# A change to a kernel

A Trainium2 kernel in raw Bass. Each change is traced through the code before it is run; then its result is given, and at the end why.

## The inputs

From the reference program:

~~~python
kernel_name = 'mk_perceiver_d2_seqx_r4_64f019'
~~~

The reference program's inputs, by name, type and shape:

~~~text
x: float32 [16, 64, 256]
ctx_1024: float32 [16, 256, 256]
mask_BxS2_ik0: int32 [16, 256]
L0_xattn_ln_l_w: float32 [256]
L0_xattn_ln_l_b: float32 [256]
L0_xattn_ln_c_w: float32 [256]
L0_xattn_ln_c_b: float32 [256]
L0_xattn_Wq: float32 [256, 1024]
L0_xattn_Wkv: float32 [256, 2048]
L0_xattn_Wo: float32 [1024, 256]
L0_xattn_bo: float32 [256]
L0_attn_wq: float32 [256, 64]
L0_attn_bq: float32 [64]
L0_attn_wqc: float32 [64, 128]
L0_attn_bqc: float32 [128]
L0_attn_wqr: float32 [256, 128]
L0_attn_bqr: float32 [128]
L0_attn_wkv: float32 [256, 64]
L0_attn_bkv: float32 [64]
L0_attn_wkr: float32 [256, 128]
L0_attn_bkr: float32 [128]
L0_attn_wkc: float32 [64, 128]
L0_attn_bkc: float32 [128]
L0_attn_wv: float32 [64, 256]
L0_attn_bv: float32 [256]
L0_attn_wo: float32 [256, 256]
L0_attn_bo: float32 [256]
L0_ffn_ln1_g: float32 [256]
L0_ffn_ln1_b: float32 [256]
L0_ffn_ln2_g: float32 [256]
L0_ffn_ln2_b: float32 [256]
L0_ffn_Wq: float32 [256, 256]
L0_ffn_Wk: float32 [256, 256]
L0_ffn_Wv: float32 [256, 256]
L0_ffn_Wo: float32 [256, 256]
L0_ffn_Wg: float32 [256, 8]
L0_ffn_W1: float32 [8, 256, 1024]
L0_ffn_b1: float32 [8, 1024]
L0_ffn_W2: float32 [8, 1024, 256]
L0_ffn_b2: float32 [8, 256]
L1_xattn_Wq: float32 [256, 256]
L1_xattn_bq: float32 [256]
L1_xattn_Wk: float32 [256, 256]
L1_xattn_bk: float32 [256]
L1_xattn_Wv: float32 [256, 256]
L1_xattn_bv: float32 [256]
L1_xattn_Wo: float32 [256, 256]
L1_xattn_bo: float32 [256]
L1_attn_W_Q: float32 [256, 256]
L1_attn_W_K: float32 [256, 256]
L1_attn_W_V: float32 [256, 256]
L1_attn_W_O: float32 [256, 256]
L1_ffn_k0: bool [512, 1024]
L1_ffn_k1: bool [1024, 1024]
L1_ffn_k2: bool [1024, 256]
L1_ffn_s0: float32 []
L1_ffn_s1: float32 []
L1_ffn_s2: float32 []
~~~

## The kernel

This version passes the check below. Parts that the changes do not touch are left out, as marked.

~~~python
from contextlib import ExitStack
import numpy as np
import concourse.bass as bass
from concourse import mybir
F32 = mybir.dt.float32
F32R = mybir.dt.float32r
BF16 = mybir.dt.bfloat16
U8 = mybir.dt.uint8
U32 = mybir.dt.uint32
I32 = mybir.dt.int32
ALU = mybir.AluOpType
ACT = mybir.ActivationFunctionType
AX_X = mybir.AxisListType.X
P = 128
B, N, D, S = 16, 64, 256, 256
T = B * N // P
KD = D // P
H = 16
INNER = 1024
VW = 66
XVW = 18
# ... lines 22 to 36 left out
def build(nc, a, out):
    with ExitStack() as ctx:
# ... lines 39 to 47 left out
        ps = ctx.enter_context(nc.psum_tensor("ps", [P, 8, 512], F32))
# ... lines 49 to 117 left out
        before = sb("before", [P, P], BF16)
        ones = sb("ones", [P, P], BF16)
# ... lines 120 to 124 left out
        class X0:
            cin = sb("x0cin", [P, 2, 4, D])
            cn = sb("x0cn", [P, 4, D])
            lat = sb("x0lat", [P, D])
# ... lines 129 to 135 left out
            v = sb("x0v", [P, 4, H, VW])
# ... lines 137 to 150 left out
        class SB:
            hT = sb("sa_hT", [P, KD, P])
# ... lines 153 to 156 left out
            v = [sb(f"sa_v{i}", [P, H, XVW]) for i in range(3)]
# ... lines 158 to 161 left out
            rinv = sb("sa_rinv", [P, H])
# ... lines 163 to 202 left out
        class X1:
# ... lines 204 to 209 left out
            v = [sb(f"x1v{i}", [P, 4, H, XVW]) for i in range(2)]
# ... lines 211 to 213 left out
            rinv = sb("x1rinv", [P, H])
# ... lines 215 to 267 left out
        ROW_BASE = {k: i * T for i, k in enumerate(("mla", "ffn", "moe", "x1", "attn", "mlp"))}
        LEAD = 5
        ITEMS = [("mla", _t) for _t in range(LEAD)]
        for _t in range(LEAD, T):
            ITEMS += [("ffn", _t - LEAD), ("mla", _t)]
        LAST_MLA = len(ITEMS) - 1
        ITEMS += [("ffn", _t) for _t in range(T - LEAD, T)] + [("attn", _t) for _t in range(T)]
        SPANS = ((0, 2 * T), (2 * T, 3 * T))
        NEXT = {"mla": "ffn", "ffn": "moe", "attn": "mlp"}
        def is_mla(n):
            return 0 <= n < len(ITEMS) and ITEMS[n][0] == "mla"
        def mla_pair(n):
            return is_mla(n) and is_mla(n + 1)
        def is_ffn(n):
            return 0 <= n < len(ITEMS) and ITEMS[n][0] == "ffn"
        def routed(span, n):
            return span == 0 and n < 2 * T and is_ffn(n)
        ROWS = {(k, _t): n * T + _t for k, n in (("mla", 0), ("mlp", 5)) for _t in range(T)}
# ... lines 286 to 292 stand in the diff
        for _n in range(-2, 2 * T + 2):
            _order += [_n + 3] * (_n + 3 < 2 * T) + [("moe", _n - 2)] * (is_ffn(_n - 2) and _n - 2 < 2 * T)
        ROW_APPLIED = {k: i + 1 for i, k in enumerate(_order)}
        ROW_APPLIED.update({2 * T + _t: 4 * T + _t + 1 for _t in range(T)})
        def row_statistics(dve, src, s, idx):
            dve.wait_ge(rn_rstd, idx + 1)
            dve.sem_inc(dve_go, 1)
            nc.vector.bn_stats(rn_st[:, s, :], src).then_inc(rn_stats, 1)
# ... lines 301 to 327 left out
        class Ring:
            def __init__(self, banks, fills, by_dve, fill, by_act_sem, by_dve_sem, more_by_dve=()):
                self.banks, self.fills, self.fill = banks, fills, fill
# ... lines 331 to 338 left out
            def wait_emptied(self, eng, t, k):
                eng.wait_ge(*self.emptied[self.at[t, k]])
            def wait_filled(self, eng, t, k):
                eng.wait_ge(self.fill, self.at[t, k] + 1)
            def wait_free(self, pe, t, k):
                n = self.at[t, k] - len(self.banks)
                if n >= 0:
                    pe.wait_ge(*self.emptied[n])
        class SA:
            fill = sem("sa_fill")
# ... lines 349 to 361 left out
            exp = sem("sa_exp")
# ... lines 363 to 365 left out
        class C0:
            fill, by_act, by_dve = SA.fill, SA.by_act, SA.by_dve
# ... lines 368 to 372 left out
            ones = sem("c0_ones")
            scores = sem("c0_scores")
            exp = sem("c0_exp")
            clip = sem("c0_clip")
            pv = sem("c0_pv")
# ... lines 378 to 381 left out
        FILLS = [(("x0", 0), k) for k in ("cT0", "cT1", "lat", "q0", "q1") + tuple(f"K{i}" for i in range(4)) + tuple(f"A{g}{par}" for g in range(4) for par in range(2))]
        for t in range(T):
            nxt = t + 1 < T
            FILLS += [(("x0", t), f"v{i}") for i in range(2 * (t > 0), 4)]
            FILLS += [(("x0", t + 1), k) for k in ("cT0", "cT1", "lat") if nxt]
            FILLS += [(("x0", t), f"v{i}") for i in range(4, 8)]
            if nxt:
                FILLS += [(("x0", t + 1), k) for k in ("q0", "q1", "A00", "A01")] + [(("x0", t), "T0")]
                FILLS += [(("x0", t + 1), k) for k in ("A10", "A11", "v0", "A20", "A21")] + [(("x0", t), "T1")]
                FILLS += [(("x0", t + 1), k) for k in ("v1", "A30", "A31")] + [(("x0", t), "y")]
            else:
# ... lines 393 to 406 stand in the diff
            for _n in range(_lo - (0 if _lo else 1), _hi + (1 if _lo else 4)):
                def _at(m, *kinds):
                    return [(m, k) for k in kinds if _lo <= m < _hi]
                def _routed(m, k):
                    return [(m, k)] if routed(_lo, m) else []
                FILLS += _at(_n, "neg")
                FILLS += _at(_n + 2, *(("lat", "rope", "qkc") if is_mla(_n + 2) else ("k", "q"))) + _at(_n - 1, "pv")
                _early = mla_pair(_n + 2)
                FILLS += _routed(_n - 3, "router") + _at(_n + 2, "v") + _at(_n + 3, "hT") * _early + _at(_n - 1, "T", "y")
                FILLS += _at(_n + 3, "hT") * (not _early) + _routed(_n - 2, "mT") + _routed(_n - 3, "rank")
        _more = [(n, "v") for n, (k, _) in enumerate(ITEMS) if k == "mla"] + [(n, k) for n, k in FILLS if k[0] == "A"]
        _more += [(("x1", t), k) for t in range(T) for k in ("cT0", "q", "k1")]
        RS = Ring([ps[:, i, :] for i in range(4)], FILLS, ("cT1", "q1", "K1", "K3", "v1", "v3", "v5", "v7", "T1", "rope", "k", "pv", "y", "router", "rank"),
                  SA.fill, SA.by_act, SA.by_dve, _more)
# ... lines 421 to 423 left out
        def wait_emptied(eng, t, k):
            RS.wait_emptied(eng, ("x0", t), k)
# ... lines 426 to 429 left out
        S_BANK, PV_BANK = (4, 5), 6
        def pe_x0(pe):
            g = X0
            def fill_cT(t, i):
# ... lines 434 to 439 left out
                last.then_inc(C0.fill, 1)
            def fill_lat(t):
                wait_bank(pe, t, "lat")
                dst = bank_of(t, "lat")
                for i in range(KD):
                    last = nc.tensor.transpose(dst[:, i * P:i * P + P], g.lat[:, i * P:i * P + P], ident)
                last.then_inc(C0.fill, 1)
            def fill_q(t, i):
                if i == 0:
                    if t == 0:
                        pe.wait_ge(ld["x0q"], 16)
                    wait_emptied(pe, t, "lat")
# ... lines 452 to 458 left out
                last.then_inc(C0.fill, 1)
            def fill_K(i):
# ... lines 461 to 468 left out
                last.then_inc(C0.fill, 1)
            def fill_A(t, gr):
# ... lines 471 to 480 left out
                for j in range(4):
                    for par in range(2):
# ... lines 483 to 485 left out
                        if j == 3:
                            last.then_inc(C0.fill, 1)
            def fill_v(t, i):
                tok, half = i // 2, i % 2
                if i == 0:
                    pe.wait_ge(C0.cT_lo, t + 1)
                    if t == 0:
                        pe.wait_ge(C0.w_lo, KD)
                wait_bank(pe, t, f"v{i}")
                dst = bank_of(t, f"v{i}")
                hi, lo = g.cT_hi[t % 2], g.cT_lo[t % 2]
                for k in range(KD):
                    for n, (m, w) in enumerate(((hi, g.wv_hi), (hi, g.wv_lo), (lo, g.wv_hi))):
                        last = nc.tensor.matmul(dst, m[:, k, tok * P:tok * P + P], w[:, k, half * 512:half * 512 + 512],
                                                start=(k == 0 and n == 0), stop=(k == KD - 1 and n == 2))
                last.then_inc(C0.fill, 1)
            def scores(t, u):
# ... lines 503 to 506 left out
                if 8 * t + u > 1:
                    pe.wait_ge(C0.exp, 8 * t + u - 1)
# ... lines 509 to 515 left out
            def values(t, pg):
# ... lines 517 to 520 left out
                if pg == 0:
                    if t == 0:
                        pe.wait_ge(C0.ones, 1)
# ... lines 524 to 531 left out
                last.then_inc(C0.pv, 1)
            def fill_T(t, pg):
# ... lines 534 to 538 left out
                last.then_inc(C0.fill, 1)
            def fill_y(t):
                if t == 0:
                    pe.wait_ge(ld["x0o"], 16)
                wait_emptied(pe, t, "T0")
                wait_emptied(pe, t, "T1")
                wait_bank(pe, t, "y")
                for k in range(8):
                    last = nc.tensor.matmul(bank_of(t, "y")[:, 0:D], g.attT[:, k, :], g.wo[:, k, :], start=(k == 0), stop=(k == 7))
                last.then_inc(C0.fill, 1)
# ... lines 549 to 557 left out
            for t in range(T):
                nxt = t + 1 < T
                for i in range(4):
                    if t == 0 or i > 1:
                        fill_v(t, i)
# ... lines 563 to 567 left out
                for i in range(4, 8):
                    fill_v(t, i)
# ... lines 570 to 572 left out
                if nxt:
# ... lines 574 to 579 left out
                    fill_v(t + 1, 0)
                    fill_A(t + 1, 2)
                    fill_T(t, 1)
                    fill_v(t + 1, 1)
                    fill_A(t + 1, 3)
                    fill_y(t)
            return values, fill_T, fill_y
        def act_x0(act):
            g = X0
            def cT(t):
                wait_filled(act, t, "cT0")
                nc.scalar.activation(g.cT[:, 0, :], bank_of(t, "cT0"), ACT.Identity, bias=vec("ln_c_b", 0), scale=vec("ln_c_w", 0)).then_inc(C0.by_act, 1)
            def lat(t):
                wait_filled(act, t, "lat")
                for i in range(KD):
                    last = nc.scalar.activation(g.latT[:, i, :], bank_of(t, "lat")[:, i * P:i * P + P], ACT.Identity,
# ... lines 596 to 609 left out
            def v(t, i):
                wait_filled(act, t, f"v{i}")
                nc.scalar.activation(g.v[:, i // 2, 0:8, 0:64], bank_of(t, f"v{i}").rearrange("p (h d) -> p h d", h=8), ACT.Copy).then_inc(C0.by_act, 1)
            def exp(t, u):
                act.wait_ge(C0.scores, 8 * t + u + 1)
                nc.scalar.activation(g.pT[:, u, :], ps[:, S_BANK[u % 2], :], ACT.Exp, scale=64.0 ** -0.5).then_inc(C0.exp, 1)
# ... lines 616 to 619 left out
            lat(0)
# ... lines 621 to 628 left out
            for t in range(T):
# ... lines 630 to 632 left out
                exp(t, 0)
                exp(t, 1)
                v(t, 2)
                exp(t, 2)
                exp(t, 3)
                if nxt:
                    cT(t + 1)
                    lat(t + 1)
                v(t, 4)
                exp(t, 4)
                exp(t, 5)
                v(t, 6)
                exp(t, 6)
                exp(t, 7)
# ... lines 647 to 665 left out
        def dve_x0(dve):
            g = X0
            def norm(t, part):
                xt = x[:, t, :]
                srcs = [g.cin[:, t % 2, k, :] for k in range(4)] + [xt]
                dsts = [g.cn[:, k, :] for k in range(4)] + [g.lat[:, :]]
# ... lines 672 to 676 left out
                elif part == 2:
                    if t > 0:
                        wait_filled(dve, t - 1, "lat")
                    ln_apply(dve, srcs, dsts, 2 * t)
                    dve.wait_ge(ln_done, 2 * t + 1)
                    ln_statistics(dve, [g.lat[:, :]], 2 * t + 1)
                else:
                    ln_apply(dve, [g.lat[:, :]], [g.lat[:, :]], 2 * t + 1)
            def cT(t):
                wait_filled(dve, t, "cT1")
                nc.vector.tensor_scalar(g.cT[:, 1, :], bank_of(t, "cT1"), vec("ln_c_w", 1), vec("ln_c_b", 1), ALU.mult, ALU.add).then_inc(C0.by_dve, 1)
                wait_emptied(dve, t, "cT0")
                wait_emptied(dve, t, "cT1")
# ... lines 690 to 705 left out
            def v(t, i):
                wait_filled(dve, t, f"v{i}")
                nc.vector.tensor_copy(g.v[:, i // 2, 8:16, 0:64], bank_of(t, f"v{i}").rearrange("p (h d) -> p h d", h=8)).then_inc(C0.by_dve, 1)
            def attend(t, pg):
                n = 2 * t + pg
                dve.wait_ge(C0.pv, n + 1)
                pv = ps[:, PV_BANK:PV_BANK + 2, 0:4 * VW].rearrange("p a (j d) -> p a j d", j=4)
                nc.vector.reciprocal(g.rinv[:, :, :], pv[:, :, :, 64]).then_inc(C0.rinv, 1)
                dve.wait_ge(C0.rinv, n + 1)
                nc.vector.tensor_tensor(g.att[:, 4 * pg:4 * pg + 4, :].rearrange("p j (a d) -> p a j d", a=2), pv[:, :, :, 0:64],
                                        g.rinv[:, :, :].rearrange("p a (j o) -> p a j o", o=1).broadcast_to((P, 2, 4, 64)), ALU.mult).then_inc(C0.att, 1)
# ... lines 717 to 719 left out
            def residual(t):
                xt = x[:, t, :]
                wait_filled(dve, t, "y")
                nc.vector.tensor_tensor(xt, bank_of(t, "y")[:, 0:D], xt, ALU.add).then_inc(C0.by_dve, 1)
                wait_emptied(dve, t, "y")
                nc.vector.tensor_tensor(xt, xt, rows[:, 0, :], ALU.add).then_inc(C0.x_done, 1)
                dve.wait_ge(C0.x_done, t + 1)
                row_statistics(dve, xt, t % 2, ROW_BASE["mla"] + t)
# ... lines 728 to 730 left out
            nc.vector.memset(g.v[:, :, :, 64:VW], 1.0).then_inc(C0.ones, 1)
# ... lines 732 to 743 left out
            for t in range(T):
# ... lines 745 to 760 left out
                attend(t, 0)
                if nxt:
                    q(t + 1)
                    A_lower(t + 1, 0)
                    attend(t, 1)
# ... lines 766 to 770 left out
                    residual(t)
                if t == 1:
                    self_tables(dve)
            return attend, attT, residual
        def pool_x0(pool):
            g = X0
            low, high = float(np.exp(np.float32(-11.0))), float(np.exp(np.float32(11.0)))
            def clip(t, u):
                pool.wait_ge(C0.exp, 8 * t + u + 1)
# ... lines 780 to 784 left out
            nc.gpsimd.memset(ones[:, :], 1.0).then_inc(pool_setup, 1)
            pool.wait_ge(pool_setup, 6)
            nc.gpsimd.affine_select(before[:, :], ones[:, :], [[1, P]], ALU.is_ge, 0.0, base=-1, channel_multiplier=-1).then_inc(pool_setup, 1)
# ... lines 788 to 795 left out
        class C1:
            fill, by_act, by_dve = SA.fill, SA.by_act, SA.by_dve
            w_hi = sem("c1_w_hi")
            w_lo = sem("c1_w_lo")
            ones = sem("c1_ones")
# ... lines 801 to 806 left out
            exp = sem("c1_exp")
            rinv = sem("c1_rinv")
            y_add = sem("c1_y_add")
            x_done = sem("c1_x_done")
        class R1:
            def bank(t, k):
                return RS.bank(("x1", t), k)
            def wait_emptied(eng, t, k):
                RS.wait_emptied(eng, ("x1", t), k)
            def wait_filled(eng, t, k):
                RS.wait_filled(eng, ("x1", t), k)
            def wait_free(pe, t, k):
                RS.wait_free(pe, ("x1", t), k)
        Q1 = ps[:, 4:8, :]
        def pe_x1(pe):
            g = X1
            def fill_cT(t, i):
# ... lines 824 to 828 left out
                last.then_inc(C1.fill, 1)
            def fill_lat(t):
                pe.wait_ge(rn_done, ROW_BASE["x1"] + t + 1)
                R1.wait_free(pe, t, "lat")
                for i in range(KD):
                    last = nc.tensor.transpose(R1.bank(t, "lat")[:, i * P:i * P + P], h[:, i * P:i * P + P], ident)
                last.then_inc(C1.fill, 1)
            def fill_q(t):
                R1.wait_emptied(pe, t, "lat")
# ... lines 838 to 842 left out
                last.then_inc(C1.fill, 1)
            def fill_k(t, i):
                if i == 0:
# ... lines 846 to 848 left out
                    R1.wait_emptied(pe, t, "cT0")
                    R1.wait_emptied(pe, t, "cT1")
# ... lines 851 to 855 left out
                last.then_inc(C1.fill, 1)
            def fill_v(t, i):
                R1.wait_free(pe, t, f"v{i}")
                for j in range(2):
                    tok = 2 * i + j
                    for k in range(KD):
                        for n, (m, w) in enumerate(((g.cT_hi, g.w_hi), (g.cT_hi, g.w_lo), (g.cT_lo, g.w_hi))):
                            last = nc.tensor.matmul(R1.bank(t, f"v{i}")[:, j * D:j * D + D], m[:, k, tok * P:tok * P + P], w[:, k, 1, :],
                                                    start=(k == 0 and n == 0), stop=(k == KD - 1 and n == 2))
                last.then_inc(C1.fill, 1)
            def quad_free(t, b, of_exp):
                if of_exp:
                    pe.wait_ge(C1.max, 2 * t + 2) if b == 0 else pe.wait_ge(C1.exp, 4 * t + 2)
                elif b == 1:
                    pe.wait_ge(C1.max, 2 * t + 1)
                elif t > 0:
                    pe.wait_ge(C1.exp, 4 * t)
            def scores(t, b):
                quad_free(t, b, False)
                if b == 0:
                    R1.wait_emptied(pe, t, "q")
                    R1.wait_emptied(pe, t, "k0")
                    R1.wait_emptied(pe, t, "k1")
# ... lines 879 to 889 left out
            def fill_neg(t, b):
                pe.wait_ge(C1.neg, 2 * t + b + 1)
                R1.wait_free(pe, t, f"neg{b}")
                nc.tensor.transpose(R1.bank(t, f"neg{b}")[:, 0:N].bitcast(BF16), g.neg[b][:, :, :].rearrange("p r c -> p (r c)"), identb[:, :]).then_inc(C1.fill, 1)
            def exponents(t, b):
                R1.wait_emptied(pe, t, f"neg{b}")
                quad_free(t, b, True)
                for kt in range(2):
                    keys = slice(b * S + kt * P, b * S + kt * P + P)
                    for hf in range(2):
                        at0 = (2 * kt + hf) * P
                        for r in range(4):
                            nc.tensor.matmul(Q1[:, r, at0:at0 + P], pick_row[32 * r:32 * r + 32, hf, :], g.negT[b][32 * r:32 * r + 32, :],
                                             start=True, stop=False, skip_group_check=True)
                        for r in range(4):
                            last = nc.tensor.matmul(Q1[:, r, at0:at0 + P], g.kT[t % 2][32 * r:32 * r + 32, hf, keys],
# ... lines 906 to 926 stand in the diff
                for i in range(KD):
                    last = nc.tensor.transpose(R1.bank(t, "T")[:, i * P:i * P + P], g.att[:, i * P:i * P + P], ident)
                last.then_inc(C1.fill, 1)
            def fill_y(t):
                R1.wait_emptied(pe, t, "T")
                R1.wait_free(pe, t, "y")
                for k in range(KD):
                    last = nc.tensor.matmul(R1.bank(t, "y")[:, 0:D], g.attT[:, k, :], xw[:, k, 3, :], start=(k == 0), stop=(k == KD - 1))
                last.then_inc(C1.fill, 1)
            def tiles():
                fill_k(0, 0)
                fill_k(0, 1)
                fill_v(0, 0)
                fill_v(0, 1)
                fill_lat(0)
                fill_q(0)
                for t in range(T - 1):
# ... lines 944 to 964 stand in the diff
                return scores, fill_pv, fill_neg, fill_T, exponents, fill_y
            return fill_cT, tiles
        def act_x1(act):
            g = X1
            def cT_upper(t, i):
                R1.wait_filled(act, t, f"cT{i}")
                if t > 0:
                    R1.wait_filled(act, t - 1, "v1")
                nc.scalar.activation(g.cT_hi[:, i, :], R1.bank(t, f"cT{i}"), ACT.Copy).then_inc(C1.cT_hi, 1)
            def lat(t):
                R1.wait_filled(act, t, "lat")
                nc.scalar.activation(g.latT[:, :, :], R1.bank(t, "lat")[:, 0:D], ACT.Copy).then_inc(C1.by_act, 1)
            def k(t):
                R1.wait_filled(act, t, "k0")
                nc.scalar.activation(g.kT[t % 2][:, 0, :], R1.bank(t, "k0"), ACT.Identity, bias=vec("xbk", 0)).then_inc(C1.by_act, 1)
            def v(t):
                R1.wait_filled(act, t, "v0")
                nc.scalar.activation(g.v[t % 2][:, 0:2, :, 0:16], R1.bank(t, "v0").rearrange("p (k h d) -> p k h d", k=2, d=16), ACT.Copy).then_inc(C1.by_act, 1)
# ... lines 983 to 985 left out
            def exps(t, b):
                act.wait_ge(C1.e_ps, 2 * t + b + 1)
                if t > 0:
                    R1.wait_filled(act, t - 1, "pv")
                for kt in range(2):
                    nc.scalar.activation(g.pT[:, b, kt, :, :, :].rearrange("p r f n -> p r (f n)"), Q1[:, :, kt * S:kt * S + S], ACT.Exp,
                                         bias=maskT[:, 2 * t + b, kt:kt + 1], scale=0.25).then_inc(C1.exp, 1)
# ... lines 993 to 997 left out
            def tiles():
                k(0)
                v(0)
                lat(0)
                for t in range(T - 1):
# ... lines 1003 to 1007 left out
                    lat(t + 1)
# ... lines 1009 to 1015 left out
        def dve_x1(dve):
# ... lines 1017 to 1020 left out
            def norm(t):
                if t > 0:
                    R1.wait_filled(dve, t - 1, "lat")
                row_apply(dve, t, x[:, t, :], [h[:, :]], "x1")
# ... lines 1025 to 1033 left out
            def k(t):
                R1.wait_filled(dve, t, "k1")
                nc.vector.tensor_scalar(g.kT[t % 2][:, 1, :], R1.bank(t, "k1"), vec("xbk", 1), None, ALU.add).then_inc(C1.by_dve, 1)
            def v(t):
                R1.wait_filled(dve, t, "v1")
                nc.vector.tensor_copy(g.v[t % 2][:, 2:4, :, 0:16], R1.bank(t, "v1").rearrange("p (k h d) -> p k h d", k=2, d=16)).then_inc(C1.by_dve, 1)
# ... lines 1040 to 1049 left out
            def attend(t):
                R1.wait_filled(dve, t, "pv")
                if t > 0:
                    R1.wait_filled(dve, t - 1, "T")
                pv = R1.bank(t, "pv")[:, 0:H * XVW].rearrange("p (h d) -> p h d", h=H)
                nc.vector.reciprocal(g.rinv[:, :], pv[:, :, 16]).then_inc(C1.rinv, 1)
                dve.wait_ge(C1.rinv, t + 1)
                nc.vector.tensor_tensor(g.att[:, :].rearrange("p (h d) -> p h d", h=H), pv[:, :, 0:16],
                                        g.rinv[:, :].rearrange("p (h o) -> p h o", o=1).broadcast_to((P, H, 16)), ALU.mult).then_inc(C1.by_dve, 1)
            def residual(t):
                xt = x[:, t, :]
                R1.wait_filled(dve, t, "y")
                nc.vector.tensor_tensor(xt, R1.bank(t, "y")[:, 0:D], xt, ALU.add).then_inc(C1.by_dve, 1)
                R1.wait_emptied(dve, t, "y")
                nc.vector.tensor_tensor(xt, xt, rows[:, 2, :], ALU.add).then_inc(C1.x_done, 1)
                dve.wait_ge(C1.x_done, t + 1)
                idx = X1_ROWS["attn", t]
                row_statistics(dve, xt, idx % 2, idx)
            def combine(t):
                moe_combine(dve, t, X1_ROWS["x1", t])
            def tiles():
# ... lines 1071 to 1073 left out
                    last = nc.vector.memset(g.neg[i][:, :, :], 0.0)
                last.then_inc(C1.ones, 1)
                k(0)
                combine(0)
                v(0)
                norm(0)
                q(0)
                combine(1)
# ... lines 1082 to 1099 stand in the diff
        def pool_x1(pool):
            for t in range(4):
                moe_collect(pool, t)
            for phase, t in X1_ROWS:
                row_rstd(pool, t, X1_ROWS[phase, t] % 2, phase, X1_ROWS[phase, t])
                if phase == "x1" and t + 4 < T:
                    moe_collect(pool, t + 4)
        y_at = ctx_views(a["ctx_1024"])
        def pe_self(pe, span, last):
# ... lines 1109 to 1112 left out
            def fill_hT(n):
                pe.wait_ge(rn_done, ROW_APPLIED[n])
                RS.wait_free(pe, n, "hT")
                for k in range(KD):
                    last = nc.tensor.transpose(RS.bank(n, "hT")[:, k * P:k * P + P], h[:, k * P:k * P + P], ident)
                last.then_inc(SA.fill, 1)
            def fill_lat(n):
                RS.wait_emptied(pe, n, "hT")
                RS.wait_free(pe, n, "lat")
                for k in range(KD):
                    last = nc.tensor.matmul(RS.bank(n, "lat")[:, 0:P], w_mla[:, k, 0:P], g.hT[:, k, :], start=(k == 0), stop=(k == 1))
                last.then_inc(SA.fill, 1)
            def fill_rope(n):
                RS.wait_free(pe, n, "rope")
                for i in range(4):
                    for k in range(KD):
                        last = nc.tensor.matmul(RS.bank(n, "rope")[:, i * P:i * P + P], w_mla[:, k, P + i * P:2 * P + i * P], g.hT[:, k, :],
                                                start=(k == 0), stop=(k == 1))
                last.then_inc(SA.fill, 1)
            def fill_qkc(n):
                RS.wait_emptied(pe, n, "lat")
# ... lines 1134 to 1136 left out
                last.then_inc(SA.fill, 1)
            def fill_qk(n, what):
                if what == "k":
                    RS.wait_emptied(pe, n, "hT")
                RS.wait_free(pe, n, what)
                for i in range(KD):
                    for k in range(KD):
                        last = nc.tensor.matmul(RS.bank(n, what)[:, i * P:i * P + P], square(n)[:, k, "qk".index(what), i * P:i * P + P], g.hT[:, k, :],
                                                start=(k == 0), stop=(k == 1))
                last.then_inc(SA.fill, 1)
            def fill_v(n):
                RS.wait_free(pe, n, "v")
                if ITEMS[n][0] == "mla":
                    last = nc.tensor.matmul(RS.bank(n, "v")[:, 0:D], g.cqkvT[:, :], w_mlac[:, 2 * P:2 * P + D], start=True, stop=True)
                else:
                    for k in range(KD):
                        last = nc.tensor.matmul(RS.bank(n, "v")[:, 0:D], g.hT[:, k, :], square(n)[:, k, 2, :], start=(k == 0), stop=(k == 1))
                last.then_inc(SA.fill, 1)
            def scores(n):
                mla = ITEMS[n][0] == "mla"
                if n > lo + 1:
                    pe.wait_ge(SA.exp, n - 1)
                elif n > lo:
                    pe.wait_ge(SA.max, n)
                elif n > 0:
                    pe.wait_ge(C1.exp, 4 * T)
                else:
                    pe.wait_ge(C0.exp, 8 * T)
# ... lines 1165 to 1182 left out
            def fill_neg(n):
                pe.wait_ge(SA.neg, n + 1)
                RS.wait_free(pe, n, "neg")
                nc.tensor.transpose(RS.bank(n, "neg")[:, 0:N].bitcast(BF16), g.neg[:, :, :].rearrange("p r c -> p (r c)"), identb[:, :]).then_inc(SA.fill, 1)
            def exponents(n):
# ... lines 1188 to 1190 left out
                else:
                    pe.wait_ge(SA.exp, n)
# ... lines 1193 to 1207 left out
            def fill_pv(n, hf):
                if hf == 0:
                    pe.wait_ge(SA.exp, n + 1)
                    RS.wait_emptied(pe, n, "v")
                    RS.wait_free(pe, n, "pv")
                for hd in range(8 * hf, 8 * hf + 8):
                    r, par = hd // 2 % 4, hd % 2
                    for b in range(2):
                        rows_b = slice(64 * b, 64 * b + 64)
                        at_p = hf * P + par * N
                        last = nc.tensor.matmul(RS.bank(n, "pv")[rows_b, hd * XVW:hd * XVW + XVW], g.pT[rows_b, r, at_p:at_p + N], g.v[n % 3][rows_b, hd, :],
                                                start=True, stop=True, skip_group_check=True)
                if hf == 1:
                    last.then_inc(SA.fill, 1)
            def fill_T(n):
                RS.wait_emptied(pe, n, "pv")
                RS.wait_free(pe, n, "T")
                for k in range(KD):
                    last = nc.tensor.transpose(RS.bank(n, "T")[:, k * P:k * P + P], g.att[:, k * P:k * P + P], ident)
                last.then_inc(SA.fill, 1)
            def fill_y(n):
                RS.wait_emptied(pe, n, "T")
                RS.wait_free(pe, n, "y")
                for k in range(KD):
                    w = w_mlao[:, k, :] if ITEMS[n][0] == "mla" else square(n)[:, k, 3, :]
                    last = nc.tensor.matmul(RS.bank(n, "y")[:, 0:D], g.attT[:, k, :], w, start=(k == 0), stop=(k == 1))
                last.then_inc(SA.fill, 1)
            def fill_mT(n):
# ... lines 1236 to 1239 left out
                last.then_inc(SA.fill, 1)
            def fill_router(n):
# ... lines 1242 to 1245 left out
                last.then_inc(SA.fill, 1)
            def fill_rank(n):
# ... lines 1248 to 1252 left out
                if t > 0:
                    nc.tensor.matmul(dst[:, 0:E], ones[:, :], picked_to[:, t - 1, :], start=False, stop=True)
                nc.tensor.matmul(dst[:, E:2 * E], ones[:, :], picked_to[:, t, :], start=True, stop=True, skip_group_check=True).then_inc(SA.fill, 1)
            pe.wait_ge(SA.ready, span + 1)
            if span == 0:
# ... lines 1258 to 1263 left out
                fill_hT(lo)
# ... lines 1265 to 1267 left out
                x0_values(T - 1, 1)
                fill_qkc(lo)
                fill_v(lo)
                x0_T(T - 1, 1)
                fill_hT(lo + 1)
                x0_y(T - 1)
            else:
# ... lines 1275 to 1300 stand in the diff
                here, ahead, front, back = lo <= n < hi, lo <= n + 1 < hi, n + 2 < hi, lo <= n - 1 < hi
                if here:
                    fill_neg(n)
                if is_mla(n + 2):
                    fill_lat(n + 2)
                    if ahead:
                        scores(n + 1)
                    fill_rope(n + 2)
                    if back:
                        fill_pv(n - 1, 0)
                    fill_qkc(n + 2)
                    if back:
                        fill_pv(n - 1, 1)
                else:
                    if ahead:
                        scores(n + 1)
                    if front:
                        fill_qk(n + 2, "k")
                    if back:
                        fill_pv(n - 1, 0)
                    if front:
                        fill_qk(n + 2, "q")
                    if back:
                        fill_pv(n - 1, 1)
                if routed(span, n - 3):
                    fill_router(n - 3)
                if front:
                    fill_v(n + 2)
                early = mla_pair(n + 2)
                if early:
                    fill_hT(n + 3)
# ... lines 1332 to 1335 left out
                if back:
                    fill_y(n - 1)
                if not early and n + 3 < hi:
                    fill_hT(n + 3)
# ... lines 1340 to 1343 left out
        def act_self(act, span, last):
            lo, hi = SPANS[span]
            g = SB
            def hT(n):
                RS.wait_filled(act, n, "hT")
                bank = RS.bank(n, "hT")
                if ITEMS[n][0] == "ffn":
                    for k in range(KD):
                        last = nc.scalar.activation(g.hT[:, k, :], bank[:, k * P:k * P + P], ACT.Identity, bias=vec("ln1_b", k), scale=vec("ln1_g", k))
                else:
                    last = nc.scalar.activation(g.hT[:, :, :], bank[:, 0:D].rearrange("p (k n) -> p k n", k=KD), ACT.Copy)
                last.then_inc(SA.by_act, 1)
            def lat(n):
                RS.wait_filled(act, n, "lat")
                nc.scalar.activation(g.cqkvT[:, :], RS.bank(n, "lat")[:, 0:P], ACT.Gelu, bias=vec("bqkv")).then_inc(SA.by_act, 1)
# ... lines 1359 to 1376 left out
            def v(n):
                RS.wait_filled(act, n, "v")
                nc.scalar.activation(g.v[n % 3][:, :, 0:16], RS.bank(n, "v")[:, 0:D].rearrange("p (h d) -> p h d", h=H), ACT.Copy).then_inc(SA.by_act, 1)
# ... lines 1380 to 1382 left out
            def exps(n):
                act.wait_ge(SA.e_ps, n + 1)
                nc.scalar.activation(g.pT[:, :, :], QS[:, :, 0:D], ACT.Exp, scale=0.25).then_inc(SA.exp, 1)
# ... lines 1386 to 1399 left out
            if span == 0:
                act.wait_ge(SA.tables, 2)
                hT(lo)
                last(T - 1)
                lat(lo)
                qkc(lo)
                rope(lo)
                hT(lo + 1)
            else:
                act.wait_ge(pool_setup, 9)
                x1_neg, x1_attT, x1_exps = last
                t = T - 1
                hT(lo)
                x1_neg(t, 0)
                x1_attT(t - 1)
                q(lo)
                x1_neg(t, 1)
                x1_exps(t, 0)
                v(lo)
# ... lines 1419 to 1426 stand in the diff
                if here:
                    neg(n)
                if is_mla(n + 2):
                    lat(n + 2)
                    qkc(n + 2)
                    rope(n + 2)
                    if mla_pair(n + 2):
                        hT(n + 3)
# ... lines 1435 to 1442 left out
                if n + 3 < hi and not mla_pair(n + 2):
                    hT(n + 3)
# ... lines 1445 to 1452 left out
        def dve_self(dve, span, last):
            lo, hi = SPANS[span]
            g = SB
            def norm(n):
                stage, t = ITEMS[n]
                if n > lo:
                    RS.wait_filled(dve, n - 1, "hT")
# ... lines 1460 to 1469 left out
            def v(n):
                RS.wait_filled(dve, n, "v")
                nc.vector.tensor_copy(g.v[n % 3][:, :, 0:16], RS.bank(n, "v")[:, 0:D].rearrange("p (h d) -> p h d", h=H)).then_inc(SA.by_dve, 1)
            def k(n):
                RS.wait_filled(dve, n, "k")
                nc.vector.tensor_copy(g.kT[n % 3][:, :, :], RS.bank(n, "k")[:, 0:D].rearrange("p (k n) -> p k n", k=KD)).then_inc(SA.by_dve, 1)
# ... lines 1476 to 1484 left out
            def attend(n):
                RS.wait_filled(dve, n, "pv")
                if n > lo:
                    RS.wait_filled(dve, n - 1, "T")
                pv = RS.bank(n, "pv")[:, 0:H * XVW].rearrange("p (h d) -> p h d", h=H)
                nc.vector.reciprocal(g.rinv[:, :], pv[:, :, 16]).then_inc(SA.rinv, 1)
                dve.wait_ge(SA.rinv, n + 1)
                nc.vector.tensor_tensor(g.att[:, :].rearrange("p (h d) -> p h d", h=H), pv[:, :, 0:16],
                                        g.rinv[:, :].rearrange("p (h o) -> p h o", o=1).broadcast_to((P, H, 16)), ALU.mult).then_inc(SA.by_dve, 1)
            def residual(n):
                stage, t = ITEMS[n]
                dst = u[:, t, :] if stage == "ffn" else x[:, t, :]
                RS.wait_filled(dve, n, "y")
                if stage == "mla":
                    dve.wait_ge(SA.x_bias, t + 1)
                nc.vector.tensor_tensor(dst, RS.bank(n, "y")[:, 0:D], dst, ALU.add).then_inc(SA.by_dve, 1)
                RS.wait_emptied(dve, n, "y")
                idx = ROWS[NEXT[stage], t]
                row_statistics(dve, dst, idx % 2, idx)
# ... lines 1504 to 1510 left out
            if span == 1:
                R1.wait_filled(dve, T - 1, "lat")
# ... lines 1513 to 1515 left out
                x0_attend, x0_attT, x0_residual = last
                rotate(lo)
                x0_attend(T - 1, 1)
                v(lo)
                norm(lo + 1)
                x0_attT(T - 1)
                x0_residual(T - 1)
            else:
# ... lines 1524 to 1533 stand in the diff
                maximum(lo)
                norm(lo + 2)
                x1_residual(t)
            for n in range(lo - (1, 0)[span], hi + (4, 1)[span]):
                ahead, front, back = lo <= n + 1 < hi, n + 2 < hi, lo <= n - 1 < hi
                if ahead:
                    maximum(n + 1)
                if is_mla(n + 2):
# ... lines 1542 to 1546 left out
                if back:
                    attend(n - 1)
# ... lines 1549 to 1556 left out
                if back:
                    residual(n - 1)
# ... lines 1559 to 1601 left out
        class MO:
# ... lines 1603 to 1609 left out
            exp = sem("mo_exp")
# ... lines 1611 to 1635 left out
        for _t in range(T):
            ROUTE.update({(_t, k): len(ROUTE) + i + 1 for i, k in enumerate(ROUTE_TILE)})
        ROUTE.update({(T, k): len(ROUTE) + i + 1 for i, k in enumerate(ROUTE_END)})
        TOP = {(_t, k): 3 * _t + i + 1 for _t in range(T) for i, k in enumerate(("top", "topf", "pick"))}
# ... lines 1640 to 1819 left out
        def act_moe(act, x1_cT):
            act.wait_ge(MO.route, ROUTE[T, "diff"])
            nc.scalar.activation(gexp[:, :], gexp[:, :], ACT.Exp).then_inc(MO.exp, 1)
# ... lines 1823 to 1875 left out
        def dve_moe(dve, x1_cT):
# ... lines 1877 to 1899 left out
            def gates():
                dve.wait_ge(MO.exp, 1)
# ... lines 1902 to 2111 left out
        def _(sp):
# ... lines 2113 to 2205 left out
            for t in range(2, T):
                R1.wait_filled(sp, t - 2, "cT1")
# ... lines 2208 to 2236 left out
        def _(act):
# ... lines 2238 to 2242 left out
            x1 = x1_tiles()
            act_self(act, 1, x1)
            act_ff(act)
        @block.vector
        def _(dve):
# ... lines 2248 to 2260 left out
            x1 = x1_tiles()
            dve_self(dve, 1, x1)
            dve_ff(dve)
        @block.tensor
        def _(pe):
# ... lines 2266 to 2270 left out
            x1 = x1_tiles()
            pe_self(pe, 1, x1)
# ... lines 2273 to 2275 left out
def _tables(i):
# ... lines 2277 to 2288 left out
    half = lambda v: np.concatenate([v[64:], v[:64]])
    vecs = {"ln_l_w": i["L0_xattn_ln_l_w"], "ln_l_b": i["L0_xattn_ln_l_b"], "ln_c_w": i["L0_xattn_ln_c_w"], "ln_c_b": i["L0_xattn_ln_c_b"],
            "bqkv": np.concatenate([i["L0_attn_bq"], i["L0_attn_bkv"]]), "bqc": i["L0_attn_bqc"], "bkc": i["L0_attn_bkc"],
            "bqr": i["L0_attn_bqr"], "bqs": half(i["L0_attn_bqr"]), "bkr": i["L0_attn_bkr"], "bks": half(i["L0_attn_bkr"]),
# ... lines 2293 to 2317 left out
~~~

## The check

Each version is built for the chip and then run in the instruction-level simulator with its race detector on. The run must end, and the outputs must be finite and agree with the reference within bounds. A version can fail by a data race, a semaphore race, a deadlock, NaN or inf, wrong values, a read of memory that it has not written, or a refusal by the build. The simulator fills memory that was never written with NaN and refuses most reads of bytes that still belong to an earlier tile.

## Change 1, to the kernel above

~~~diff
--- before.py
+++ after.py
@@ -286,7 +286,7 @@
         ROWS.update({(NEXT[k], _t): T + n for n, (k, _t) in enumerate(ITEMS[:2 * T])})
         _order = [("x1", 0), ("x1", 1)]
         for _t in range(T):
-            _order += [("x1", _t + 2)] * (_t + 2 < T) + [("attn", _t - 1)] * (_t > 0)
+            _order += [("attn", _t - 1)] * (_t > 0) + [("x1", _t + 2)] * (_t + 2 < T)
         X1_ROWS = {k: 3 * T + n for n, k in enumerate(_order + [("attn", T - 1)])}
         ROWS.update(X1_ROWS)
         _order = [0]
@@ -393,14 +393,13 @@
                 FILLS += [(0, "hT"), (("x0", t), "T0"), (0, "lat"), (0, "rope"), (0, "qkc"), (0, "v"), (("x0", t), "T1"), (1, "hT"), (("x0", t), "y")]
         X1_FILLS = [(("x1", 0), k) for k in ("cT0", "cT1", "k0", "k1", "v0", "v1", "lat", "q")]
         for t in range(T - 1):
-            X1_FILLS += [(("x1", t - 1), "pv")] * (t > 0) + [(("x1", t + 1), "cT0"), (("x1", t + 1), "cT1"), (("x1", t), "neg0")]
-            X1_FILLS += [(("x1", t - 1), "T")] * (t > 0) + [(("x1", t + 1), "lat"), (("x1", t + 1), "k0"), (("x1", t), "neg1")]
-            X1_FILLS += [(("x1", t + 1), "k1"), (("x1", t + 1), "q")] + [(("x1", t - 1), "y")] * (t > 0)
-            X1_FILLS += [(("x1", t + 1), "v0"), (("x1", t + 1), "v1")]
+            X1_FILLS += [(("x1", t + 1), "cT0"), (("x1", t + 1), "cT1")] + [(("x1", t - 1), "pv")] * (t > 0) + [(("x1", t), "neg0")]
+            X1_FILLS += [(("x1", t - 1), "T")] * (t > 0) + [(("x1", t + 1), "lat"), (("x1", t + 1), "k0")] + [(("x1", t - 1), "y")] * (t > 0)
+            X1_FILLS += [(("x1", t), "neg1"), (("x1", t + 1), "k1"), (("x1", t + 1), "q"), (("x1", t + 1), "v0"), (("x1", t + 1), "v1")]
         _lo = 2 * T
-        X1_FILLS += [(("x1", T - 2), "pv"), (_lo, "hT"), (("x1", T - 1), "neg0"), (("x1", T - 2), "T"), (_lo, "k"), (_lo, "q"), (("x1", T - 1), "neg1"),
-                     (_lo, "v"), (_lo + 1, "hT"), (("x1", T - 2), "y"), (_lo + 1, "k"), (_lo + 1, "q"), (("x1", T - 1), "pv"), (("x1", T - 1), "T"),
-                     (_lo + 1, "v"), (("x1", T - 1), "y"), (_lo + 2, "hT")]
+        X1_FILLS += [(_lo, "hT"), (_lo, "k"), (("x1", T - 2), "pv"), (("x1", T - 1), "neg0"), (("x1", T - 2), "T"), (_lo, "q"), (("x1", T - 2), "y"),
+                     (("x1", T - 1), "neg1"), (_lo, "v"), (_lo + 1, "hT"), (_lo + 1, "k"), (_lo + 1, "q"), (_lo + 1, "v"), (("x1", T - 1), "pv"),
+                     (("x1", T - 1), "T"), (("x1", T - 1), "y"), (_lo + 2, "hT")]
         for _lo, _hi in SPANS:
             if _lo:
                 FILLS += X1_FILLS
@@ -906,21 +905,23 @@
                                                     g.qbd[t % 2][32 * r:32 * r + 32, hf, b, :, :].rearrange("p a n -> p (a n)"),
                                                     start=False, stop=True, skip_group_check=True)
                 last.then_inc(C1.e_ps, 1)
-            def fill_pv(t):
-                pe.wait_ge(C1.exp, 4 * t + 4)
-                if t == 0:
-                    pe.wait_ge(C1.ones, 1)
-                R1.wait_emptied(pe, t, "v0")
-                R1.wait_emptied(pe, t, "v1")
-                R1.wait_free(pe, t, "pv")
-                for hd in range(H):
+            def fill_pv(t, half):
+                if half == 0:
+                    pe.wait_ge(C1.exp, 4 * t + 4)
+                    if t == 0:
+                        pe.wait_ge(C1.ones, 1)
+                    R1.wait_emptied(pe, t, "v0")
+                    R1.wait_emptied(pe, t, "v1")
+                    R1.wait_free(pe, t, "pv")
+                for hd in range(8 * half, 8 * half + 8):
                     hf, r, par = hd // 8, hd // 2 % 4, hd % 2
                     for kt in range(2):
                         for b in range(2):
                             last = nc.tensor.matmul(R1.bank(t, "pv")[64 * b:64 * b + 64, hd * XVW:hd * XVW + XVW],
                                                     g.pT[:, b, kt, r, hf, par * N:par * N + N], g.v[t % 2][:, 2 * b + kt, hd, :],
                                                     start=(kt == 0), stop=(kt == 1), skip_group_check=True)
-                last.then_inc(C1.fill, 1)
+                if half == 1:
+                    last.then_inc(C1.fill, 1)
             def fill_T(t):
                 R1.wait_emptied(pe, t, "pv")
                 R1.wait_free(pe, t, "T")
@@ -944,21 +945,23 @@
                     old = t > 0
                     scores(t, 0)
                     if old:
-                        fill_pv(t - 1)
+                        fill_pv(t - 1, 0)
                     fill_cT(t + 1, 0)
                     fill_cT(t + 1, 1)
+                    if old:
+                        fill_pv(t - 1, 1)
                     scores(t, 1)
                     fill_neg(t, 0)
                     if old:
                         fill_T(t - 1)
                     fill_lat(t + 1)
                     fill_k(t + 1, 0)
+                    if old:
+                        fill_y(t - 1)
                     fill_neg(t, 1)
                     exponents(t, 0)
                     fill_k(t + 1, 1)
                     fill_q(t + 1)
-                    if old:
-                        fill_y(t - 1)
                     exponents(t, 1)
                     fill_v(t + 1, 0)
                     fill_v(t + 1, 1)
@@ -1082,18 +1085,18 @@
                 dve.wait_ge(C1.ones, 1)
                 for t in range(T - 1):
                     maximum(t, 0)
-                    if t > 0:
-                        attend(t - 1)
                     norm(t + 1)
                     cT_lower(t + 1, 0)
                     cT_lower(t + 1, 1)
+                    if t > 0:
+                        attend(t - 1)
                     maximum(t, 1)
+                    if t > 0:
+                        residual(t - 1)
                     if t + 2 < T:
                         combine(t + 2)
                     k(t + 1)
                     q(t + 1)
-                    if t > 0:
-                        residual(t - 1)
                     v(t + 1)
                 return maximum, attend, residual
             return cT_lower, tiles
@@ -1275,26 +1278,28 @@
                 pe.wait_ge(ld["sq1"], 64)
                 x1_scores, x1_pv, x1_neg, x1_T, x1_exponents, x1_y = last
                 t = T - 1
+                fill_hT(lo)
                 x1_scores(t, 0)
-                x1_pv(t - 1)
-                fill_hT(lo)
+                x1_pv(t - 1, 0)
+                fill_qk(lo, "k")
+                x1_pv(t - 1, 1)
                 x1_scores(t, 1)
                 x1_neg(t, 0)
                 x1_T(t - 1)
-                fill_qk(lo, "k")
                 fill_qk(lo, "q")
+                x1_y(t - 1)
                 x1_neg(t, 1)
                 x1_exponents(t, 0)
                 fill_v(lo)
                 fill_hT(lo + 1)
-                x1_y(t - 1)
+                fill_qk(lo + 1, "k")
                 x1_exponents(t, 1)
-                fill_qk(lo + 1, "k")
                 fill_qk(lo + 1, "q")
-                x1_pv(t)
+                x1_pv(t, 0)
+                fill_v(lo + 1)
+                x1_pv(t, 1)
                 scores(lo)
                 x1_T(t)
-                fill_v(lo + 1)
                 x1_y(t)
                 fill_hT(lo + 2)
             for n in range(lo - (1, 0)[span], hi + (4, 1)[span]):
@@ -1419,8 +1424,8 @@
                 hT(lo + 1)
                 x1_exps(t, 1)
                 q(lo + 1)
+                v(lo + 1)
                 x1_attT(t)
-                v(lo + 1)
                 hT(lo + 2)
             for n in range(lo - (1, 0)[span], hi + (2, 1)[span]):
                 here, front, back = lo <= n < hi, n + 2 < hi, lo <= n - 1 < hi
@@ -1524,10 +1529,10 @@
                 x1_maximum, x1_attend, x1_residual = last
                 t = T - 1
                 x1_maximum(t, 0)
+                k(lo)
                 x1_attend(t - 1)
                 x1_maximum(t, 1)
                 norm(lo + 1)
-                k(lo)
                 x1_residual(t - 1)
                 k(lo + 1)
                 x1_attend(t)
~~~

### Trace

1. The hunks in order.
- `X1_ROWS`: in each trip `("attn", t-1)` now precedes `("x1", t+2)`; touches row indices, slot parity `idx % 2` and the Pool loop.
- `X1_FILLS`: new order for the ring on PSUM banks 0-3, in the loop and the tail.
- `fill_pv(t, half)`: two halves; waits in half 0, increment of `C1.fill` in half 1.
- PE `tiles`: cT fills sit between the pv halves; `fill_y` precedes `fill_neg(t, 1)`.
- DVE `tiles`: `attend` after `cT_lower`; `residual` before `combine`.
- `pe_self` tail: `fill_hT(lo)` first, pv split, y and v moved.
- `act_self` tail: `v(lo+1)` before `x1_attT(t)`.
- `dve_self` tail: `k(lo)` before `x1_attend(t - 1)`.

2. Row order, T = 8. New list: x1 0, x1 1, x1 2 (t=0), attn 0, x1 3, attn 1, x1 4, ..., attn 4, x1 7, attn 5, attn 6, then the appended attn 7. DVE issues `combine(0)`, `combine(1)`; trip 0 `combine(2)`; trip 1 `residual(0)`, `combine(3)`; trip 5 `residual(4)`, `combine(7)`; trip 6 `residual(5)`; tail `x1_residual(6)`, `x1_residual(7)`. The lists agree. Pool follows `for phase, t in X1_ROWS` with the same parity, so both sides moved together. Could `moe_collect(t+4)` now be late? It follows x1 row t, whose combine precedes that of t+4 by four trips, so DVE reaches the row Pool waits for. The bodies of `row_rstd` and `moe_collect` are left out.

3. Does the PE increment `C1.fill` in the order of the list? Trip t>0: pv half 0 has no increment, then cT0, cT1, pv half 1, neg0, T, lat, k0, y, neg1, k1, q, v0, v1. List: cT0, cT1, pv, neg0, T, lat, k0, y, neg1, k1, q, v0, v1. Equal. At t=0 pv, T and y drop out of both.
Tail, PE: hT16, k16, pv6, neg0, T6, q16, y6, neg1, v16, hT17, k17, q17, v17, pv7, T7, y7, hT18. The list is the same.

4. Do the emptying orders agree per engine? `emptied` counts per engine, so a swap would release the wrong bank.
DVE list in the loop: cT0, cT1, pv, y, k1, q, v1. DVE code: `cT_lower` 0 and 1, `attend`, `residual`, `k`, `q`, `v`. Equal.
ACT list: neg0, T, lat, k0, neg1, v0, the same relative order as before the change, which suits an unchanged ACT body.
Tail DVE: k16, pv6, y6, k17, pv7, y7; code `k(lo)`, attend 6, residual 6, `k(lo + 1)`, attend 7, residual 7. Equal.
Tail ACT: hT16, neg0, T6, q16, neg1, v16, hT17, q17, v17, T7, hT18; the code with `v(lo+1)` ahead of `x1_attT(t)` gives exactly that.

5. Is the open pv bank overwritten while cT0 and cT1 are filled? Call pv fill n; cT0 and cT1 are n-2 and n-1, so the three banks differ modulo 4. The former owner of the pv bank is n-4, which is v0(t): n-3 is v1(t). `R1.wait_free(pe, t, "pv")` runs in half 0, before the first write, and waits for v0(t) to be emptied, which ACT does in the trip before. cT0 follows k1 and cT1 follows q, both emptied by DVE earlier. For pv7 in the tail, the former owner is hT17; v17 is n-1, another bank.

6. Does the split harm accumulation? `hd // 8` equals `half`. For each head, kt=0 and kt=1 complete before the next head; the b halves are partitions 0-63 and 64-127, separate quadrants. The Trainium skill's PSUM page says that `first_mm` clears bits, not data, over a bank and the quadrants written, so finished heads keep their sums. cT fills in other banks do not touch these bits.

7. Can a reader see a half-filled pv? Only half 1 increments, as its last matmul. The Trainium skill's TensorE page has matmuls complete in program order, so `wait_filled(..., "pv")` covers both halves. The cT increments before it cannot stand in, since the count for pv is higher. `exps(t, b)` waits for pv(t-1), so `pT` is read before it is rewritten. `v(t+1)` writes the slot of `g.v` that pv(t-1) read; it waits for v0 or v1 of t+1, later in the PE queue than both halves.

8. Deadlock in a middle trip. `scores(t,0)` needs exps and q, k of earlier work. pv half 0 needs `C1.exp` 4t, v0(t-1) and v1(t-1) emptied, and v0(t) emptied for its bank, all of earlier work. DVE: `maximum(t,0)`, `norm(t+1)` waits lat(t), `cT_lower` waits cT fills, which PE issues without `attend`. Then `attend` waits pv, whose half 1 follows cT directly. PE `scores(t,1)` needs only max 2t+1. `fill_T` needs `attend` and bank cT0, emptied; lat follows cT1; k0 follows pv; y follows neg0; neg1 follows T; k1 follows lat; q follows k0; v0 follows y(t-1), emptied by `residual(t-1)`; v1 follows neg1.
`residual` precedes `k` and `q` on DVE: does its y depend on them? y needs attT(t-1) from ACT, and comes before neg1, k1 and q on PE. No cycle. `exponents(t,0)` needs max 2t+2, which comes ahead of `residual`.

9. A question stays on ACT: `cT_lower` now precedes `attend`, so ACT must not put `attT(t-1)` ahead of `cT_upper(t+1)`. The deciding lines, 1003 to 1007, are left out. The cT, neg, T order of fills and `lat(t + 1)` right after them suggest cT first.

10. The tail for deadlock. PE opens with hT16, waiting `rn_done` 4T+1 = 33 from `norm(lo)`. That call is not among the diff's DVE lines, so it falls in the omitted start after `R1.wait_filled(dve, T - 1, "lat")`, ahead of `x1_maximum(t, 0)`; it needs no score of t=7. hT16 takes the bank of k1(7), emptied. k16 waits ACT `hT(lo)`, ACT's first tail item. DVE max, `k(lo)`, attend 6 meet k16, pv6 in order. q16 takes k16's bank, emptied by then. y6 takes pv6's. k17 takes y6's: `x1_residual(t - 1)` precedes `k(lo + 1)`, and y6 is filled before. `norm(lo+1)` waits hT16 filled, at the front. k17 before `exponents(t,1)` waits ACT hT17, which follows `x1_exps(t,0)` and v16; `exponents(t,0)` is already issued. pv7 waits exp 32; `x1_exps(t,1)` precedes `q(lo+1)`. v17 takes v16's bank, emptied before hT17.

11. Buffers in the tail. Is `g.hT` overwritten early? ACT's hT17 waits its fill, behind k16, q16 and v16 on PE; hT18's fill follows k17, q17 and v17. `attT` for t=7 waits T7, behind y6 on PE. `att` for 7 waits T6 by `wait_filled(dve, t - 1, "T")`. `h` for row 18 is behind hT17 filled. `scores(lo)` waits `C1.exp` 4T = 32, so Q1 is read out. `kT[16 % 3]` written earlier by DVE has no printed alias with X1.

12. No listed order disagrees, every moved fill finds its bank released, and no operand form is new. The riskiest access is pv half 0 written ahead of the cT fills; `R1.wait_free(pe, t, "pv")` in half 0, with the increment in half 1, closes it. The remaining doubt is the unseen ACT order of step 9 and the Pool bodies. The forecast is a pass.

Verdict before the run: it passes the check (chance of passing: 88 in 100).

### Result

The version passed the check. It also gave the right result on a Trainium2 chip.

## Why change 1 passed

A near version failed with a data race:

~~~text
PsumBankConflict: PSUM bank conflict (core 0): DVE READ(ps) and the earlier PE WRITE(ps) both use PSUM bank 0, partitions 0-31, and nothing orders them: the earlier instruction is PE instruction #6692 and engine DVE is only synchronized with PE instructions through #6687.
Prior Instruction I-14119 :  PE Matmult out=[dt.float32@ps_set+162:[[4096, 64], [1, 18]]] in=[dt.float32@x1v1_220_set+162:[[1152, 128], [1, 18]], dt.float32@x1pT_229_set+192:[[4096, 128], [1, 64]]] start_tensor_calc=True stop_tensor_calc=False tile_size=(128, 64) tile_position=(0, 0) 
[cut]
~~~

From that version to this one:

~~~diff
--- before.py
+++ after.py
@@ -399,5 +399,5 @@
         _lo = 2 * T
         X1_FILLS += [(_lo, "hT"), (_lo, "k"), (("x1", T - 2), "pv"), (("x1", T - 1), "neg0"), (("x1", T - 2), "T"), (_lo, "q"), (("x1", T - 2), "y"),
-                     (("x1", T - 1), "neg1"), (_lo, "v"), (_lo + 1, "hT"), (_lo + 1, "k"), (_lo + 1, "q"), (("x1", T - 1), "pv"), (_lo + 1, "v"),
+                     (("x1", T - 1), "neg1"), (_lo, "v"), (_lo + 1, "hT"), (_lo + 1, "k"), (_lo + 1, "q"), (_lo + 1, "v"), (("x1", T - 1), "pv"),
                      (("x1", T - 1), "T"), (("x1", T - 1), "y"), (_lo + 2, "hT")]
         for _lo, _hi in SPANS:
~~~

The place most easily broken is the tail of `X1_FILLS`. `wait_filled` waits for `self.fill` to reach `self.at[t, k] + 1`, a position in that list, while the PE simply increments `C1.fill` once per fill in the order it issues them. The list must therefore repeat the PE's increment order.

Only `if half == 1:` lets pv increment, and the tail issues `x1_pv(t, 0)`, `fill_v(lo + 1)`, `x1_pv(t, 1)`. So v of `_lo + 1` increments before pv of `T - 1`, and the list has `(_lo + 1, "v"), (("x1", T - 1), "pv")`.

The near version listed pv before v. DVE's `R1.wait_filled(dve, t, "pv")` in `attend` was then met by v's increment, with half 1 still writing. The two list positions also exchange banks. The message fits: DVE reads `ps` in bank 0 against PE #6692, a pv matmul (18 columns, operands `x1v1` and `x1pT`), while DVE is synchronized only through #6687. Likely #6687 is v's last matmul, and #6692 falls in half 1. The rule, one increment per fill in list order, comes from the code; that two engines must not touch one bank and quadrant unordered is on the PSUM page.

The trace in hindsight. The forecast was right. Step 3 decided it: its tail order "v17, pv7, T7, y7, hT18" matches the PE calls with the increment in half 1, the very point where the near version differs. Step 7 adds that only half 1 signals. Step 5's bank recount holds in the loop (cT0 and cT1, then pv, former owner v0) and in the tail (pv7 four fills after hT17).

Step 2's "four trips" holds only for t = 2 and 3, since `combine(0)` and `combine(1)` run before the loop; the order it argues for is unaffected.

Step 9 rested on left-out ACT lines and step 2 on the left-out bodies of `row_rstd` and `moe_collect`; step 10 placed `norm(lo)` in omitted lines. The pass settles these doubts for the simulator, and the chip run gave the right result.

To carry over. When a fill is split around another fill in a ring whose waits are positions in a list, place its list entry where the half that increments the semaphore is issued, and compare the list with the PE's increments one by one, the tail included.
